# A change to a kernel

A Trainium2 kernel in raw Bass. Each change is traced through the code before it is run; then its result is given, and at the end why.

## The inputs

The reference program's inputs, by name, type and shape:

~~~text
L0_attn_query: float32 [1, 1024, 256]
L0_attn_w_q: float32 [256, 2048]
L0_attn_b_q: float32 [2048]
L0_attn_w_k: float32 [256, 2048]
L0_attn_b_k: float32 [2048]
L0_attn_w_v: float32 [256, 2048]
L0_attn_b_v: float32 [2048]
L0_attn_w_o: float32 [2048, 256]
L0_attn_b_o: float32 [256]
L0_ffn_gate_w: float32 [32, 256]
L0_ffn_gate_bias: float32 [32]
L0_ffn_w1: float32 [32, 256, 128]
L0_ffn_w2: float32 [32, 128, 256]
L0_ffn_w3: float32 [32, 256, 128]
L0_ffn_shared_gate: float32 [256, 256]
L0_ffn_shared_up: float32 [256, 256]
L0_ffn_shared_down: float32 [256, 256]
L0_c: float32 [1, 256]
L0_wmod: float32 [256, 1536]
L1_attn_Wqkv_w: float32 [4096, 256]
L1_attn_Wqkv_b: float32 [4096]
L1_attn_lambda_q1: float32 [128]
L1_attn_lambda_k1: float32 [128]
L1_attn_lambda_q2: float32 [128]
L1_attn_lambda_k2: float32 [128]
L1_attn_subln_w: float32 [256]
L1_attn_out_w: float32 [256, 2048]
L1_attn_out_b: float32 [256]
L1_ffn_gate_w: float32 [704, 256]
L1_ffn_up_w: float32 [704, 256]
L1_ffn_down_w: float32 [256, 704]
L1_ffn_gate_s: float32 [704]
L1_ffn_up_s: float32 [704]
L1_ffn_down_s: float32 [256]
L1_c: float32 [1, 256]
L1_wmod: float32 [256, 1536]
L2_attn_Wq: float32 [256, 256]
L2_attn_bq: float32 [256]
L2_attn_Wk: float32 [256, 256]
L2_attn_bk: float32 [256]
L2_attn_Wv: float32 [256, 256]
L2_attn_bv: float32 [256]
L2_attn_Wo: float32 [256, 256]
L2_attn_bo: float32 [256]
L2_ffn_w_gate: float32 [1024, 256]
L2_ffn_w_up: float32 [1024, 256]
L2_ffn_w_down: float32 [256, 1024]
L2_c: float32 [1, 256]
L2_wmod: float32 [256, 1536]
L3_attn_W_in: float32 [256, 256]
L3_attn_b_in: float32 [256]
L3_attn_W_gx: float32 [8, 32, 16]
L3_attn_b_gx: float32 [8, 16]
L3_attn_W_ga: float32 [8, 32, 16]
L3_attn_b_ga: float32 [8, 16]
L3_attn_a_real: float32 [128]
L3_attn_a_imag: float32 [128]
L3_attn_W_out: float32 [256, 256]
L3_attn_b_out: float32 [256]
L3_ffn_W_base: float32 [256, 256]
L3_ffn_b_base: float32 [256]
L3_ffn_router_W: float32 [8, 256]
L3_ffn_A: float32 [8, 16, 256]
L3_ffn_Bw: float32 [8, 256, 16]
L3_c: float32 [1, 256]
L3_wmod: float32 [256, 1536]
~~~

## The kernel

This version passes the check below. Parts that the changes do not touch are left out, as marked.

~~~python
from contextlib import ExitStack
import numpy as np
import concourse.bass as bass
from concourse import mybir
F32 = mybir.dt.float32
BF16 = mybir.dt.bfloat16
U32 = mybir.dt.uint32
I32 = mybir.dt.int32
ALU = mybir.AluOpType
ACT = mybir.ActivationFunctionType
AX_X = mybir.AxisListType.X
P = 128
# ... lines 13 to 22 left out
def carve(base, *shapes):
    at, parts = 0, []
    for shape in shapes:
# ... lines 26 to 30 left out
        elif len(shape) == 3:
# ... lines 32 to 34 left out
class Core:
    def __init__(self, nc, ctx):
        self.nc = nc
        self.ctx = ctx
        self.taken = {}
        sb, ps = self.sb, self.psum
        self.ps = ps("acc", [P, 8, BANK], F32)
# ... lines 42 to 85 left out
    def sb(self, name, shape, dt, ctx=None):
        return (ctx or self.ctx).enter_context(self.nc.sbuf_tensor(self.unique(name), shape, dt))
    def psum(self, name, shape, dt):
        return self.ctx.enter_context(self.nc.psum_tensor(name, shape, dt))
    def sem(self, name, ctx=None):
        return (ctx or self.ctx).enter_context(self.nc.semaphore(self.unique(name)))
# ... lines 92 to 95 left out
        self.core, self.n, self.s = core, n, core.norm_sems
        self.layer, self.which = divmod(n, 2)
# ... lines 98 to 100 left out
        core, s = self.core, self.s
# ... lines 102 to 107 left out
        core, s = self.core, self.s
# ... lines 109 to 112 left out
        core, s = self.core, self.s
# ... lines 114 to 117 left out
        core, s = self.core, self.s
# ... lines 119 to 125 left out
        core, s = self.core, self.s
# ... lines 127 to 136 left out
        self.core, self.layer, self.s = core, layer, core.norm_sems
# ... lines 138 to 143 left out
        core, s, cols, rows = self.core, self.s, self.cols, self.rows
# ... lines 145 to 159 left out
        core, s = self.core, self.s
# ... lines 161 to 164 left out
        core, s, cols = self.core, self.s, self.cols
# ... lines 166 to 170 left out
        core, s, rows = self.core, self.s, self.rows
        before = 5 * self.layer
# ... lines 173 to 179 left out
        dve.wait_ge(s["gate"], before + 3)
        dve.tensor_scalar(gate, gate, 0.25, None, ALU.max).then_inc(s["gate"], 1)
        dve.wait_ge(s["gate"], before + 4)
        dve.scalar_tensor_tensor(out=gate, in0=core.sgn[:], scalar=-1.0, in1=gate, op0=ALU.add, op1=ALU.mult).then_inc(s["gate"], 1)
    def load_next(self, sp, A):
        if self.layer + 1 < LAYERS:
            sp.wait_ge(self.s["rows"], self.layer + 1)
            sp.dma_start(self.core.wmod[:], A[f"wmod{self.layer + 1}"]).then_inc(self.core.s_wmod, 16)
def start(core, A):
    nc = core.nc
    norm = Norm(core, 0)
    mod = Modulation(core, 0, 4, 5)
# ... lines 192 to 198 stand in the diff
            sp.dma_start(core.x[:], A["x"]).then_inc(core.s_x, 16)
            sp.dma_start(core.wmod[:], A["wmod0"]).then_inc(core.s_wmod, 16)
            core.load_early(sp, A, 0)
            mod.load_next(sp, A)
        @block.gpsimd
        def _(pool):
            pool.memset(core.half_neg[:], -0.5).then_inc(s_const, 1)
            pool.memset(core.eps[:], LN_EPS).then_inc(s_const, 1)
            pool.memset(core.ident[:], 0.0).then_inc(s_const, 1)
            pool.memset(core.ident_bf[:], 0.0).then_inc(s_const, 1)
            pool.memset(core.causal_bf[:], 0.0).then_inc(s_const, 1)
            pool.wait_ge(s_const, 5)
# ... lines 211 to 243 left out
def attention_l0(core, A, norm):
# ... lines 245 to 249 left out
    x, ht, ps = core.x, core.ht, core.ps
# ... lines 251 to 253 left out
    before = [sum(chunks[:s]) for s in range(STEPS + 1)]
# ... lines 255 to 258 left out
    GROUPS = {3: (0, 1, "q0"), 4: (1, 1, "k1"), 5: (2, 1, "q1"), 6: (3, 1, "v0"), 7: (4, 1, "v1"),
# ... lines 260 to 262 left out
    FIRST = ((0, "k0"), (0, "q0"), (0, "k1"), (0, "q1"), (0, "v0"), (0, "v1"), (1, "k0"))
    NG, NF = len(GROUPS), len(FIRST)
    with ExitStack() as ctx:
# ... lines 266 to 278 left out
        bias_loaded = core.sem("bias_loaded", ctx)
        wo_loaded = core.sem("wo_loaded", ctx)
        projected = core.sem("projected", ctx)
        kept = core.sem("kept", ctx)
        scored = core.sem("scored", ctx)
        maxed = core.sem("maxed", ctx)
        exped = core.sem("exped", ctx)
        inverted = core.sem("inverted", ctx)
        normed = core.sem("normed", ctx)
        turned = core.sem("turned", ctx)
        turned_kept = core.sem("turned_kept", ctx)
        valued = core.sem("valued", ctx)
        att_kept = core.sem("att_kept", ctx)
# ... lines 292 to 302 stand in the diff
            sp.dma_start(wo[:], A["l0_wo"]).then_inc(wo_loaded, 16)
            sp.dma_start(bo[:], A["l0_bo"].to_broadcast([P, D])).then_inc(wo_loaded, 16)
            sp.wait_ge(projected, NF - 1)
            sp.dma_start(w[0][:], A["l0_wqkv"][2]).then_inc(w_sem[0], 16)
            with sp.Fori(0, PAIRS - 2) as p:
                sp.wait_ge(projected, p * NG + NF + index_of[1, "v1"] + 1)
                sp.dma_start(w[1][:], A["l0_wqkv"][bass.ds(2 * p + 3, 1)].rearrange("a p n -> (a p) n")).then_inc(w_sem[1], 16)
                sp.wait_ge(projected, p * NG + NF + index_of[0, "v1"] + 1)
                sp.dma_start(w[0][:], A["l0_wqkv"][bass.ds(2 * p + 4, 1)].rearrange("a p n -> (a p) n")).then_inc(w_sem[0], 16)
            sp.wait_ge(projected, (PAIRS - 2) * NG + NF + index_of[1, "v1"] + 1)
            sp.dma_start(w[1][:], A["l0_wqkv"][HEADS - 1]).then_inc(w_sem[1], 16)
            sp.wait_ge(att_kept, 4 * PAIRS + 1)
            core.load_arena(sp, A, 0)
# ... lines 316 to 323 stand in the diff
                        last = pe.matmul(W, w[b][:, (part * KT + k) * HD:(part * KT + k + 1) * HD], ht[:, k, c * BANK:c * BANK + BANK],
                                         start=(k == 0), stop=(k == KT - 1))
                else:
                    for j in range(4):
                        t = (4 * c + j) * P
                        for k in range(KT):
                            last = pe.matmul(W[:, j * P:j * P + P], ht[:, k, t:t + P], w[b][:, (part * KT + k) * HD:(part * KT + k + 1) * HD],
                                             start=(k == 0), stop=(k == KT - 1))
                last.then_inc(projected, 1)
            def scores(p, s):
                b, i = (s // TILES) % 2, s % TILES
                pe.wait_ge(exped, STEPS * p + s - 2 + 1 + CREDIT)
                n = causal_blocks(i) * P
# ... lines 337 to 351 left out
            def values(p, s):
# ... lines 353 to 355 left out
                for j in range(causal_blocks(i)):
                    if j % 4 == 0:
                        pe.wait_ge(turned_kept, PER_PAIR * p + before[s] + j // 4 + 1 + CREDIT)
                    last = pe.matmul(V[:, (i % 4) * P:(i % 4) * P + P], v[b][:, j, :], probs_t[:, s % 2, j, :],
                                     start=(j == 0), stop=(j == causal_blocks(i) - 1))
                last.then_inc(valued, 1)
            def pair(p, is_last):
                for s in range(1, STEPS + (not is_last)):
                    if s == TILES:
                        pe.wait_ge(kept, NG * p + NF + index_of[1, "q1"] + 1)
                    if s == STEPS:
                        pe.wait_ge(kept, NG * p + NF + index_of[0, "q1"] + 1)
                    scores(p, s)
                    transposes(p, s - 1)
                    if s in GROUPS and not (is_last and s >= TILES):
# ... lines 371 to 375 left out
                        group(b, what, NG * p + NF + j)
                    if s - 1 == 0:
                        pe.wait_ge(kept, NG * p + NF - 1)
                    if s - 1 == TILES:
                        pe.wait_ge(kept, NG * p + NF + index_of[1, "v1"] + 1)
# ... lines 381 to 384 left out
            for n, (b, what) in enumerate(FIRST):
                group(b, what, n)
                if n == 5:
                    pe.wait_ge(kept, 4)
# ... lines 389 to 395 left out
            pe.wait_ge(att_kept, 4 * PAIRS + 1)
            for i in range(TILES):
                if i >= 2:
                    pe.wait_ge(added, i - 1)
                for h in range(HEADS):
                    last = pe.matmul(S[i % 2][:, 0:D], att[:, h, i * P:i * P + P], wo[:, h, :],
                                     start=(h == 0), stop=(h == HEADS - 1))
                last.then_inc(outed, 1)
                if i >= 1:
                    norm.turn(pe, i - 1, T)
            norm.turn(pe, TILES - 1, T)
        @block.scalar
        def _(act):
# ... lines 409 to 414 stand in the diff
                                   ACT.Copy).then_inc(kept, 1)
                else:
                    act.activation(kt[b][:, c * BANK:c * BANK + BANK], W, ACT.Identity,
                                   bias=w[b][:, BIAS_K:BIAS_K + 1]).then_inc(kept, 1)
            def exps(p, s):
                n = causal_blocks(s % TILES) * P
                act.wait_ge(maxed, STEPS * p + s + 1)
                act.wait_ge(turned, turned_by(p, s - 2))
                act.activation(probs[:, s % 2, 0:n], S[s % 2][:, 0:n], ACT.Exp, bias=nmax[:, s % 2:s % 2 + 1],
                               accum_out=rsum[:, s % 2:s % 2 + 1]).then_inc(exped, 1)
            def pair(p, is_last):
                for s in range(1, STEPS + (not is_last)):
                    if s < STEPS:
# ... lines 428 to 430 left out
                    if s in GROUPS and not (is_last and s >= TILES):
                        j, b, what = GROUPS[s]
                        if what[0] != "q":
                            keep(b, what, NG * p + NF + j)
# ... lines 435 to 439 left out
            with act.Fori(0, PAIRS - 1) as p:
                pair(p, False)
            pair(PAIRS - 1, True)
            for i in range(TILES):
                norm.keep(act, i, T)
        @block.gpsimd
        def _(pool):
            for i in range(TILES):
                norm.root(pool, i)
        @block.vector
        def _(dve):
            dve.sem_inc(turned_kept, CREDIT)
# ... lines 452 to 457 stand in the diff
            def keep_att(p, s):
                dve.wait_ge(valued, STEPS * p + s + 1 + CREDIT)
                h, c = 2 * p + s // TILES, (s % TILES) // 4
                dve.tensor_scalar(att[:, bass.ds(h, 1), c * BANK:c * BANK + BANK].rearrange("p a t -> p (a t)"), V,
                                  bias_v[:, bass.ds(h, 1)], None, ALU.add).then_inc(att_kept, 1)
            def maxes(p, s):
                n = causal_blocks(s % TILES) * P
                dve.wait_ge(scored, STEPS * p + s + 1)
                dve.tensor_reduce(nmax[:, s % 2:s % 2 + 1], S[s % 2][:, 0:n], AX_X, ALU.max,
                                  negate=True).then_inc(maxed, 1)
            def scale_rows(p, s):
                n = causal_blocks(s % TILES) * P
# ... lines 470 to 484 left out
            def pair(p, is_last):
                for s in range(1, STEPS + (not is_last)):
# ... lines 487 to 490 left out
                    if s in GROUPS and GROUPS[s][2][0] == "q" and not (is_last and s >= TILES):
                        keep_q(GROUPS[s][1], GROUPS[s][2], NG * p + NF + GROUPS[s][0])
# ... lines 493 to 523 left out
EXPERTS, TOP, GROUPS_OF, TOP_GROUPS, GROUP = 32, 4, 4, 2, 8
# ... lines 525 to 531 left out
def moe(core, A, norm):
    nc = core.nc
    x, xn, ht, ps = core.x, core.xn, core.ht, core.ps
    with ExitStack() as moe_ctx:
# ... lines 536 to 540 left out
        picked = core.sb("picked", [P, TILES * TOP, D], F32, moe_ctx)
        wexp = [core.sb(f"wexp{r}", [P, 2 * 2 * KT * FFN + 2 * D], F32, moe_ctx) for r in range(RING)]
        loaded = [core.sem(f"e_loaded{r}", moe_ctx) for r in range(RING)]
        route(core, A, slots_in, idx, wk, shared, picked, wexp, loaded)
        experts(core, A, slots_in, slots_out, wexp, loaded)
        combine(core, slots_out, idx, wk, shared, picked, norm)
def route(core, A, slots_in, idx, wk, shared, picked, wexp, loaded):
    nc = core.nc
    x, xn, ht, ps = core.x, core.xn, core.ht, core.ps
    with ExitStack() as ctx:
# ... lines 551 to 581 left out
        zeroed = core.sem("zeroed", ctx)
        gated = core.sem("r_gated", ctx)
        sigmoid_done = core.sem("sigmoid_done", ctx)
        step = core.sem("route_step", ctx)
        chosen_done = core.sem("chosen_done", ctx)
        placed = core.sem("placed", ctx)
        idx_done = core.sem("idx_done", ctx)
        scattered = core.sem("scattered", ctx)
        upped = core.sem("upped", ctx)
        silued = core.sem("silued", ctx)
        hid_done = core.sem("hid_done", ctx)
        downed = core.sem("downed", ctx)
        shared_done = core.sem("shared_done", ctx)
# ... lines 595 to 601 stand in the diff
            for r in range(RING):
                sp.dma_start(wexp[r][:], A["l0_wexp"][r]).then_inc(loaded[r], 16)
            sp.wait_ge(const_done, 6)
            for q in range(4):
                sp.dma_start(slots_in.rearrange("(q p r) d -> q p (r d)", q=4, p=P)[q], zero[:]).then_inc(zeroed, 16)
            mod.load_next(sp, A)
            sp.wait_ge(zeroed, 64)
        @block.gpsimd
        def _(pool):
            pool.memset(zero[:], 0.0).then_inc(const_done, 1)
            pool.memset(earlier[:], 1.0).then_inc(const_done, 1)
            pool.memset(ones_bf[:], 1.0).then_inc(const_done, 1)
            pool.iota(iota_e[:], pattern=[[1, EXPERTS]], base=0, channel_multiplier=0,
                      allow_small_or_imprecise_dtypes=True).then_inc(const_done, 1)
            pool.memset(gsum[:], PAD).then_inc(const_done, 1)
# ... lines 617 to 623 stand in the diff
                for k in range(TOP):
                    j = i * TOP + k
                    pool.indirect_dma_start(out=slots_in, out_offset=bass.IndirectOffsetOnAxis(ap=idx[:, j:j + 1], axis=0),
                                            in_=xn[:, i, :], in_offset=None, bounds_check=SLOTS - 1,
                                            oob_is_err=False).then_inc(scattered, 16)
            pool.wait_ge(scattered, 16 * TILES * TOP)
        @block.tensor
        def _(pe):
            pe.wait_ge(core.arena_in, 16)
            for i in range(TILES):
                for k in range(KT):
                    last = pe.matmul(logits[:, i * EXPERTS:(i + 1) * EXPERTS], ht[:, k, i * P:i * P + P], gw[:, k, :],
                                     start=(k == 0), stop=(k == KT - 1))
# ... lines 637 to 680 left out
        def _(dve):
# ... lines 682 to 740 left out
                hidden(n)
            dve.wait_ge(placed, 1)
            for i in range(TILES):
                last = dve.tensor_tensor(prod[:, i, :, :], hot[:, i, :, :], where[:, i:i + 1, :].to_broadcast([P, TOP, EXPERTS]), ALU.mult)
            after(last)
            after(dve.tensor_reduce(pos4[:].rearrange("p t k -> p (t k)"), prod3, AX_X, ALU.add))
            after(dve.scalar_tensor_tensor(out=slot[:], in0=eidf[:], scalar=float(CAP), in1=pos4[:], op0=ALU.mult, op1=ALU.add))
            after(dve.tensor_scalar(late[:], pos4[:], float(CAP), DROPPED, ALU.is_ge, ALU.mult))
            dve.tensor_tensor(idx[:], slot[:].rearrange("p t k -> p (t k)"), late[:].rearrange("p t k -> p (t k)"), ALU.add).then_inc(idx_done, 1)
            after(dve.tensor_scalar(early[:], pos4[:], float(CAP), None, ALU.is_lt))
            dve.tensor_tensor(wk[:], s4[:].rearrange("p t k -> p (t k)"), early[:].rearrange("p t k -> p (t k)"), ALU.mult)
            mod.keep_cols(dve)
# ... lines 753 to 758 stand in the diff
    PAIRS = EXPERTS // 2
    ROUNDS = PAIRS // RING
    with ExitStack() as ctx:
        rows = [core.sb(f"rows{r}", [P, D], F32, ctx) for r in range(RING)]
        w13, w2 = zip(*(carve(wexp[r], (4, KT, FFN), (2, D)) for r in range(RING)))
        bt = [core.sb(f"bt{r}", [P, KT, P], F32, ctx) for r in range(2)]
        sil = [core.sb(f"sil{r}", [P, P], F32, ctx) for r in range(2)]
        hid = [core.sb(f"ehid{r}", [P, P], F32, ctx) for r in range(2)]
        res = [core.sb(f"res{r}", [P, D], F32, ctx) for r in range(RING)]
        rows_loaded = [core.sem(f"rows_loaded{r}", ctx) for r in range(RING)]
        turned = core.sem("e_turned", ctx)
        bt_kept = core.sem("bt_kept", ctx)
        upped = core.sem("e_upped", ctx)
        silued = core.sem("e_silued", ctx)
        hid_done = core.sem("e_hid", ctx)
        downed = core.sem("e_downed", ctx)
        res_kept = core.sem("res_kept", ctx)
        stored = [core.sem(f"e_stored{r}", ctx) for r in range(RING)]
        in_rows = slots_in.rearrange("(q p) d -> q p d", p=P)
        out_rows = slots_out.rearrange("(q p) d -> q p d", p=P)
        T = [ps[:, b, 0:D].rearrange("p (k t) -> p k t", k=KT) for b in range(2)]
# ... lines 780 to 786 stand in the diff
                for r in range(RING):
                    q = bass.ds(g * RING + RING + r, 1)
                    sp.wait_ge(downed, RING * g + r + 1 + CREDIT)
                    sp.dma_start(wexp[r][:], A["l0_wexp"][q].rearrange("a p n -> (a p) n")).then_inc(loaded[r], 16)
        @block.tensor
        def _(pe):
            pe.sem_inc(downed, CREDIT)
            pe.sem_inc(upped, CREDIT)
            def turn(g, r):
                q = RING * g + r
                pe.wait_ge(rows_loaded[r], 16 * (g + 1))
                pe.wait_ge(bt_kept, q - 2 + 1 + CREDIT)
                for k in range(KT):
# ... lines 800 to 820 left out
            def round_(g, is_last):
                for r in range(RING):
                    if r + 1 < RING:
                        turn(g, r + 1)
                    elif not is_last:
# ... lines 826 to 835 left out
        def _(act):
# ... lines 837 to 850 left out
            def round_(g, is_last):
                for r in range(RING):
                    if r + 1 < RING:
                        keep_turned(g, r + 1)
                    elif not is_last:
# ... lines 856 to 890 left out
        @block.gpsimd
        def _(pool):
            with pool.Fori(0, ROUNDS) as g:
                for r in range(RING):
                    q = g * RING + r
                    pool.wait_ge(res_kept, q + 1 + CREDIT)
                    pool.dma_start(out_rows[bass.ds(q, 1)].rearrange("a p n -> (a p) n"), res[r][:]).then_inc(stored[r], 16)
            for r in range(RING):
                pool.wait_ge(stored[r], 16 * ROUNDS)
def combine(core, slots_out, idx, wk, shared, picked, norm):
    nc = core.nc
    with ExitStack() as ctx:
        gathered = [core.sem(f"gathered{i}", ctx) for i in range(TILES // 2)]
# ... lines 904 to 910 stand in the diff
                if i >= LAG:
                    norm.root(pool, i - LAG)
                for k in range(TOP):
                    j = i * TOP + k
                    pool.indirect_dma_start(out=picked[:, j, :], out_offset=None, in_=slots_out,
                                            in_offset=bass.IndirectOffsetOnAxis(ap=idx[:, j:j + 1], axis=0),
                                            bounds_check=SLOTS - 1, oob_is_err=False).then_inc(gathered[i // 2], 16)
            for i in range(TILES - LAG, TILES):
                norm.root(pool, i)
        @block.tensor
        def _(pe):
            for i in range(TILES):
                norm.turn(pe, i, banks)
# ... lines 924 to 928 left out
        def _(dve):
            n = 0
            for i in range(TILES):
                if i % 2 == 0:
                    dve.wait_ge(gathered[i // 2], 2 * 16 * TOP)
                for k in range(TOP):
                    j = i * TOP + k
                    dve.scalar_tensor_tensor(out=shared[:, i, :], in0=picked[:, j, :], scalar=wk[:, j:j + 1],
# ... lines 937 to 950 left out
def attention_l1(core, A, norm):
    nc = core.nc
    GROUPS, HD, MAPS = 4, 128, 2
# ... lines 954 to 958 left out
    x, ht, ps = core.x, core.ht, core.ps
# ... lines 960 to 964 left out
    FIRST = [(None, "k", 0, 0), (0, "q", 0, 0), (None, "k", 0, 1), (0, "q", 0, 1), (0, "q", 1, 0), (0, "q", 1, 1),
             (None, "v", 0, 0)]
    NF = len(FIRST)
# ... lines 968 to 983 left out
    with ExitStack() as ctx:
# ... lines 985 to 1001 left out
        on = core.sb("on", [P, 2, VD], F32, ctx)
# ... lines 1003 to 1017 left out
        kept = core.sem("kept", ctx)
# ... lines 1019 to 1024 left out
        turned_kept = core.sem("turned_kept", ctx)
        valued = core.sem("valued", ctx)
        o_kept = core.sem("o_kept", ctx)
        squared = core.sem("squared", ctx)
        meaned = core.sem("meaned", ctx)
        rms_done = core.sem("rms_done", ctx)
        on_done = core.sem("on_done", ctx)
        outed = core.sem("outed", ctx)
        added = core.sem("added", ctx)
        bo_gated = core.sem("bo_gated", ctx)
        CREDIT = 2
        TURN_CREDIT = 6
        S = [ps[:, 0:2, :].rearrange("p a b -> p (a b)"), ps[:, 2:4, :].rearrange("p a b -> p (a b)")]
# ... lines 1038 to 1045 stand in the diff
            return NT * g + turn_index[kind, t, c]
        @block.sync
        def _(sp):
            def load(dst, name, g, sem):
                if isinstance(g, int):
                    sp.dma_start(dst[:], A[name][g]).then_inc(sem, 16)
                else:
                    sp.dma_start(dst[:], A[name][bass.ds(g, 1)].rearrange("a p n -> (a p) n")).then_inc(sem, 16)
            load(wq[1], "l1_wq", 1, q_loaded[1])
            sp.dma_start(osq[:].rearrange("p a b -> p (a b)"), A["l1_lambda"].to_broadcast([P, 4 * HD])).then_inc(lam_loaded, 16)
            sp.dma_start(subln[:], A["l1_subln"]).then_inc(lam_loaded, 16)
            sp.dma_start(wo[:], A["l1_wo"]).then_inc(wo_loaded, 16)
            sp.dma_start(bo[:], A["l1_bo"].to_broadcast([P, D])).then_inc(wo_loaded, 16)
            sp.wait_ge(kept, NF - 1)
            load(wq[0], "l1_wq", 2, q_loaded[0])
            with sp.Fori(0, GROUPS - 2) as g:
                sp.wait_ge(kept, order(g, 5, PLAN[5][0]) + 1)
                load(wkv, "l1_wkv", g + 1, kv_loaded)
                sp.wait_ge(kept, order(g, 8, PLAN[8][0]) + 1)
                load(wq[1], "l1_wq", 2 * g + 3, q_loaded[1])
                sp.wait_ge(kept, order(g, 12, PLAN[12][0]) + 1)
                load(wq[0], "l1_wq", 2 * g + 4, q_loaded[0])
            g = GROUPS - 2
            sp.wait_ge(kept, order(g, 5, PLAN[5][0]) + 1)
            load(wkv, "l1_wkv", g + 1, kv_loaded)
            sp.wait_ge(kept, order(g, 8, PLAN[8][0]) + 1)
            load(wq[1], "l1_wq", 2 * g + 3, q_loaded[1])
            sp.wait_ge(turned_kept, NT * GROUPS + CREDIT)
            core.load_arena(sp, A, 1)
        @block.tensor
# ... lines 1076 to 1083 stand in the diff
                        for kk in range(KT):
                            at = (MAPS * KT * HD) + kk * VD
                            last = pe.matmul(W[:, j * VD:(j + 1) * VD], ht[:, kk, t:t + P], wkv[:, at:at + VD],
                                             start=(kk == 0), stop=(kk == KT - 1))
                else:
                    w = wkv if part == "k" else wq[b]
                    for kk in range(KT):
                        at = (m * KT + kk) * HD
                        last = pe.matmul(W, w[:, at:at + HD], ht[:, kk, c * BANK:c * BANK + BANK],
                                         start=(kk == 0), stop=(kk == KT - 1))
                last.then_inc(projected, 1)
            def scores(g, s, m):
                b, i = (s // TILES) % 2, s % TILES
# ... lines 1097 to 1103 left out
            def turn(g, t):
                pe.wait_ge(mixed_done, STEPS * g + t + 1 + CREDIT)
                for c in range(chunks[t]):
                    n = turn_no(g, "p", t, c)
                    bank = turn_index["p", t, c] % 2
                    pe.wait_ge(turned_kept, n - 2 + 1 + CREDIT)
                    for j in range(4 * c, min(4 * c + 4, causal_blocks(t % TILES))):
                        last = pe.transpose(T[bank][:, (j % 4) * P:(j % 4) * P + P], mixed[:, t % 2, j * P:j * P + P],
                                            core.ident[:])
                    last.then_inc(turned, 1)
            def turn_out(g, t):
                n = turn_no(g, "o", t, 0)
                bank = turn_index["o", t, 0] % 2
                pe.wait_ge(on_done, STEPS * g + t + 1 + CREDIT)
                pe.wait_ge(turned_kept, n - 2 + 1 + CREDIT)
                for j in range(KT):
                    last = pe.transpose(T[bank][:, j * P:j * P + P], on[:, t % 2, j * P:j * P + P], core.ident[:])
# ... lines 1121 to 1129 left out
            def kv_group(g, is_last):
                for s in range(1, STEPS):
                    if s in (8, 12):
                        c = (s - 8) // 4
                        at = 6 if c == 0 else 8
                        pe.wait_ge(kept, order(g, at, PLAN[at][-1]) + 1)
                    if s == 4:
                        pe.wait_ge(kept, order(g, 3, PLAN[3][0]) + 1)
# ... lines 1138 to 1148 left out
                    if s - 1 == 0:
                        pe.wait_ge(kept, NG * g + NF)
                    if s - 1 in (2, 4, 6):
                        at = {2: 1, 4: 4, 6: 5}[s - 1]
                        pe.wait_ge(kept, order(g, at, PLAN[at][0]) + 1)
# ... lines 1154 to 1163 left out
                if not is_last:
                    pe.wait_ge(kept, order(g, 16, PLAN[16][1]) + 1)
# ... lines 1166 to 1172 left out
            for n, what in enumerate(FIRST):
# ... lines 1174 to 1176 left out
                if n == 4:
                    pe.wait_ge(kept, 4)
# ... lines 1179 to 1189 left out
                    last = pe.matmul(S[i % 2][:, 0:D], att[:, h, i * P:i * P + P], wo[:, h, :],
                                     start=(h == 0), stop=(h == 2 * GROUPS * KT - 1))
                last.then_inc(outed, 1)
                if i >= 1:
                    norm.turn(pe, i - 1, T)
            norm.turn(pe, TILES - 1, T)
        @block.scalar
        def _(act):
            act.sem_inc(exped, CREDIT)
            act.sem_inc(o_kept, 1)
            act.wait_ge(lam_step, 2)
            act.activation(lam[:, 2:4], lam[:, 0:2], ACT.Exp).then_inc(lam_exp, 1)
# ... lines 1202 to 1207 stand in the diff
                n = causal_blocks(s % TILES) * P
                act.wait_ge(maxed, MICRO * g + MAPS * s + m + 1)
                act.wait_ge(mixed_done, STEPS * g + s - 2 + 1 + CREDIT)
                act.activation(ex[:, s % 2, m, 0:n], S[m][:, 0:n], ACT.Exp, bias=nmax[:, s % 2, m:m + 1],
                               accum_out=rsum[:, s % 2, m:m + 1]).then_inc(exped, 1)
            def keep_o(g, t):
                act.wait_ge(valued, STEPS * g + t + 1 + CREDIT)
                act.wait_ge(on_done, STEPS * g + t - 2 + 1 + CREDIT)
                act.activation(o[:, t % 2, :], O, ACT.Copy).then_inc(o_kept, 1)
                act.wait_ge(o_kept, STEPS * g + t + 1 + 1)
                act.activation(osq[:, t % 2, :], o[:, t % 2, :], ACT.Square, scale=float(VD) ** -0.5,
                               accum_out=ssq[:, t % 2:t % 2 + 1]).then_inc(squared, 1)
# ... lines 1220 to 1262 left out
        def _(dve):
            dve.sem_inc(turned_kept, CREDIT)
            dve.sem_inc(mixed_done, CREDIT)
            dve.sem_inc(on_done, CREDIT)
            dve.wait_ge(lam_loaded, 32)
            for j in range(2):
                dve.tensor_tensor_reduce(out=lam_rows[:, 2 * j, :], in0=lam_rows[:, 2 * j, :], in1=lam_rows[:, 2 * j + 1, :],
                                         scale=1.0, scalar=0.0, op0=ALU.mult, op1=ALU.add,
                                         accum_out=lam[:, j:j + 1]).then_inc(lam_step, 1)
            dve.wait_ge(lam_exp, 1)
            dve.tensor_tensor(lam[:, 4:5], lam[:, 3:4], lam[:, 2:3], ALU.subtract).then_inc(lam_step, 1)
            dve.wait_ge(lam_step, 3)
            dve.tensor_scalar(lam[:, 5:6], lam[:, 4:5], -LAMBDA_INIT, None, ALU.add).then_inc(lam_step, 1)
            dve.wait_ge(lam_step, 4)
# ... lines 1277 to 1282 stand in the diff
                                      ALU.add, ALU.mult).then_inc(kept, 1)
                else:
                    dve.tensor_tensor(v[:, 2 * c:2 * c + 2, :], W.rearrange("p (t d) -> p t d", t=2),
                                      wkv[:, KV_BIAS + MAPS:].rearrange("p (a d) -> p a d", a=1).to_broadcast([P, 2, VD]),
                                      ALU.add).then_inc(kept, 1)
            def maxes(g, s):
                n = causal_blocks(s % TILES) * P
                for m in range(MAPS):
                    dve.wait_ge(scored, MICRO * g + MAPS * s + m + 1)
                    dve.tensor_reduce(nmax[:, s % 2, m:m + 1], S[m][:, 0:n], AX_X, ALU.max,
                                      negate=True).then_inc(maxed, 1)
            def turned_by(g, kind, t):
                if t >= 0:
# ... lines 1296 to 1364 left out
def swiglu(core, A, hidden, scaled, run, units_before, norm):
    nc = core.nc
    x, ht, ps = core.x, core.ht, core.ps
    sizes = [min(P, hidden - f) for f in range(0, hidden, P)]
    NF = len(sizes)
    TILES_BEFORE = TILES * run
    UNITS = [(c, f) for c in range(CHUNKS) for f in range(NF)]
    with ExitStack() as ctx:
        wg, wu, wd, *scales_of = carve(core.arena, (KT, hidden), (KT, hidden), (NF, D), *scaled * [(2, NF), (D,)])
        if scaled:
            scales, down_s = scales_of
        gate_row = core.sb("gate_row", [P, D], F32, ctx)
        sil = core.sb("sil", [P, 2, BANK], F32, ctx)
        hid = core.sb("hid", [P, CHUNKS, NF, BANK], F32, ctx)
        gated = core.sb("gated", [P, 2, D], F32, ctx)
        s = core.ffn_sems
# ... lines 1381 to 1387 stand in the diff
            mod.load_next(sp, A)
        @block.tensor
        def _(pe):
            def up(n):
                c, f = UNITS[n]
                m = sizes[f]
                if n >= 2:
                    pe.wait_ge(s["hid_done"], units_before + n - 1)
                for part, w in enumerate((wg, wu)):
                    for k in range(KT):
                        last = pe.matmul(ps[0:m, 2 * (n % 2) + part, :], w[:, k, f * P:f * P + m],
                                         ht[:, k, c * BANK:c * BANK + BANK], start=(k == 0), stop=(k == KT - 1))
                last.then_inc(s["upped"], 1)
            def down(c):
                pe.wait_ge(s["hid_done"], units_before + NF * (c + 1))
                for j in range(4):
# ... lines 1404 to 1406 left out
                    for f in range(NF):
                        m = sizes[f]
                        last = pe.matmul(OUT[i % 2], hid[0:m, c, f, j * P:j * P + P], wd[0:m, f, :],
                                         start=(f == 0), stop=(f == NF - 1))
# ... lines 1411 to 1416 left out
            for n in range(len(UNITS)):
                up(n)
                if n == NF + 1:
# ... lines 1420 to 1441 left out
        def _(dve):
# ... lines 1443 to 1473 left out
            for n in range(len(UNITS)):
                hidden_unit(n)
                if n == NF + 1:
# ... lines 1477 to 1484 left out
def attention_l2(core, A, norm):
# ... lines 1486 to 1490 left out
    x, ht, ps = core.x, core.ht, core.ps
    with ExitStack() as ctx:
# ... lines 1493 to 1508 left out
        kept = core.sem("kept", ctx)
# ... lines 1510 to 1514 left out
        normed = core.sem("normed", ctx)
        turned = core.sem("turned", ctx)
        turned_kept = core.sem("turned_kept", ctx)
        valued = core.sem("valued", ctx)
        att_kept = core.sem("att_kept", ctx)
        outed = core.sem("outed", ctx)
        gated_done = core.sem("gated_done", ctx)
        bo_done = core.sem("bo_done", ctx)
        CREDIT = 2
        TURN_CREDIT = 4
        S = [ps[:, 0:2, :].rearrange("p a b -> p (a b)"), ps[:, 2:4, :].rearrange("p a b -> p (a b)")]
        T = [ps[:, 4, :], ps[:, 5, :]]
# ... lines 1527 to 1533 stand in the diff
            sp.dma_start(bo[:], A["l2_bo"].to_broadcast([P, D])).then_inc(wo_loaded, 16)
            core.load_arena(sp, A, 2)
        @block.tensor
        def _(pe):
            pe.sem_inc(valued, CREDIT)
            pe.sem_inc(turned, TURN_CREDIT)
            pe.sem_inc(outed, 1)
            pe.wait_ge(core.early_in, 48)
            for n, (part, m, c) in enumerate(GROUPS):
                if n >= 4:
                    pe.wait_ge(kept, n - 3)
                W = ps[:, 4 + n % 4, :]
                if part < 2:
                    for k in range(KT):
                        last = pe.matmul(W, w[:, part, k, m * P:m * P + P], ht[:, k, c * BANK:c * BANK + BANK],
                                         start=(k == 0), stop=(k == KT - 1))
                else:
                    for j in range(2):
                        t = (2 * m + j) * P
                        for k in range(KT):
                            last = pe.matmul(W[:, j * D:j * D + D], ht[:, k, t:t + P], w[:, part, k, :],
                                             start=(k == 0), stop=(k == KT - 1))
                last.then_inc(projected, 1)
            pe.wait_ge(kept, len(GROUPS))
# ... lines 1558 to 1575 left out
            def values(g, u):
# ... lines 1577 to 1580 left out
                for j in range(TILES):
                    if j % 4 == 0:
                        pe.wait_ge(turned_kept, 2 * (STEPS * g + u) + j // 4 + 1 + CREDIT)
                    last = pe.matmul(V[r:r + HD, h // 2, :], v[:, j, h * HD:h * HD + HD], probs_t[:, u % 2, j, :],
# ... lines 1585 to 1609 left out
        def _(act):
            act.sem_inc(exped, CREDIT)
            act.wait_ge(core.early_in, 48)
            for n, (part, m, c) in enumerate(GROUPS):
# ... lines 1614 to 1616 left out
                act.wait_ge(kept, n)
                W = ps[:, 4 + n % 4, :]
                if part == 1:
                    act.activation(kt[:, m, c * BANK:c * BANK + BANK], W, ACT.Identity,
                                   bias=bias[:, 1, m:m + 1]).then_inc(kept, 1)
                else:
                    act.activation(v[:, 2 * m:2 * m + 2, :], W.rearrange("p (t d) -> p t d", t=2),
                                   ACT.Copy).then_inc(kept, 1)
# ... lines 1625 to 1629 left out
            def keep_att(g, t):
                act.wait_ge(valued, STEPS * g + HEADS * (t + 1) + CREDIT)
                act.wait_ge(outed, 2 * g + t - 1 + 1)
                for k in range(KT):
                    last = act.activation(att[:, t, k, :], V[:, k, :], ACT.Identity, bias=bias[:, 2, k:k + 1])
# ... lines 1635 to 1653 left out
        def _(dve):
# ... lines 1655 to 1657 left out
            for n, (part, m, c) in enumerate(GROUPS):
# ... lines 1659 to 1661 left out
                if n > 0:
                    dve.wait_ge(kept, n)
                dve.tensor_scalar(qt[:, m, c * BANK:c * BANK + BANK], ps[:, 4 + n % 4, :], bias[:, 0, m:m + 1], SCALE,
                                  ALU.add, ALU.mult).then_inc(kept, 1)
# ... lines 1666 to 1670 left out
            dve.wait_ge(kept, len(GROUPS))
            def copy_q(g, t):
                tile = 2 * g + t
                at = slice(tile * P, tile * P + P) if isinstance(g, int) else bass.ds(tile * P, P)
# ... lines 1675 to 1691 left out
            def add(g, t):
# ... lines 1693 to 1696 left out
                at = slice(tile, tile + 1) if isinstance(g, int) else bass.ds(tile, 1)
# ... lines 1698 to 1732 left out
def recurrence_l3(core, A, norm):
    nc = core.nc
    x, ht, ps = core.x, core.ht, core.ps
    FRAMES = TOKENS // FRAME
    with ExitStack() as ctx:
# ... lines 1738 to 1774 left out
        kept = core.sem("r_kept", ctx)
        gates = core.sem("r_gates", ctx)
        gated_act = core.sem("r_gated_act", ctx)
        step = core.sem("r_step", ctx)
        c_ready = core.sem("r_c_ready", ctx)
        a_exp = core.sem("r_a_exp", ctx)
        decayed = core.sem("r_decayed", ctx)
        angle = core.sem("r_angle", ctx)
        waved = core.sem("r_waved", ctx)
        squared = core.sem("r_squared", ctx)
        rooted = core.sem("r_rooted", ctx)
        half_done = core.sem("r_half", ctx)
        ready = core.sem("r_ready", ctx)
        keep_done = core.sem("r_keep", ctx)
        outed = core.sem("r_outed", ctx)
# ... lines 1790 to 1796 stand in the diff
            sp.dma_start(b_out[:], A["l3_bout"].to_broadcast([P, D])).then_inc(out_loaded, 16)
            core.load_arena(sp, A, 3)
        @block.gpsimd
        def _(pool):
            pool.memset(keep[:], 1.0).then_inc(keep_done, 1)
            pool.wait_ge(keep_done, 1)
            pool.memset(keep[:].rearrange("p (f n) -> p f n", n=FRAME)[:, :, 0:1], 0.0).then_inc(keep_done, 1)
            pool.memset(ones[:], 1.0).then_inc(keep_done, 1)
            pool.memset(base[:], 0.0).then_inc(keep_done, 1)
            for i in range(TILES):
                norm.root(pool, i)
        @block.tensor
        def _(pe):
# ... lines 1810 to 1816 left out
            pe.wait_ge(kept, KT)
# ... lines 1818 to 1836 left out
        def _(act):
            for m in range(KT):
                act.wait_ge(projected, 2 * m + 2)
                act.activation(xh[:, m, :], ps[:, 2 * m:2 * m + 2, :].rearrange("p a b -> p (a b)"), ACT.Identity,
                               bias=cols[:, m:m + 1]).then_inc(kept, 1)
# ... lines 1842 to 1946 left out
def lora_l3(core, A):
    nc = core.nc
    x, ht, ps = core.x, core.ht, core.ps
    E, R = 8, 16
    SCALING = 32.0 / R
    with ExitStack() as ctx:
# ... lines 1953 to 1956 left out
        which = core.sb("which", [P, TILES, 8], U32, ctx)
        which_f = core.sb("which_f", [P, TILES], F32, ctx)
        hot = core.sb("hot", [P, TILES, E], F32, ctx)
        picked = core.sb("l_picked", [P, TILES, P], F32, ctx)
        inner = core.sb("inner", [P, TILES, P], F32, ctx)
        gated = core.sb("gated", [P, 2, D], F32, ctx)
        iota_done = core.sem("iota_done", ctx)
        routed = core.sem("routed", ctx)
        step = core.sem("l_step", ctx)
        picked_done = core.sem("picked_done", ctx)
        turned = core.sem("l_turned", ctx)
        inner_kept = core.sem("inner_kept", ctx)
        outed = core.sem("l_outed", ctx)
# ... lines 1970 to 1976 stand in the diff
                      allow_small_or_imprecise_dtypes=True).then_inc(iota_done, 1)
        @block.tensor
        def _(pe):
            pe.wait_ge(core.arena_in, 64)
            for i in range(TILES):
                for k in range(KT):
                    last = pe.matmul(IN[i], ht[:, k, i * P:i * P + P], w_a[:, k, :], start=(k == 0), stop=(k == KT - 1))
                if i % 3 == 2 or i == TILES - 1:
                    last.then_inc(routed, 1)
            for i in range(TILES):
                pe.wait_ge(picked_done, i + 1)
                if i >= 2:
                    pe.wait_ge(inner_kept, i - 1)
                pe.transpose(ps[:, 3 + i % 2, 0:P], picked[:, i, :], core.ident[:]).then_inc(turned, 1)
# ... lines 1991 to 2004 left out
        def _(dve):
# ... lines 2006 to 2025 left out
            for i in range(TILES):
                dve.tensor_tensor(picked[:, i, :].rearrange("p (e r) -> p e r", e=E),
# ... lines 2028 to 2097 left out
    return np.broadcast_to(row.reshape(1, -1), (P, row.size))
def rows_by_partition(w):
    return w.reshape(-1, P, w.shape[1]).transpose(1, 0, 2)
def adaln_stack(nc, A, out):
    attention = (attention_l0, attention_l1, attention_l2, recurrence_l3)
    ffn = (moe, ffn_l1, ffn_l2)
    with ExitStack() as ctx:
        core = Core(nc, ctx)
        start(core, A)
        for layer in range(LAYERS):
            core.use_layer(layer)
            attention[layer](core, A, Norm(core, 2 * layer + 1))
            if layer + 1 < LAYERS:
# ... lines 2111 to 2117 stand in the diff
                sp.wait_ge(core.s_x, 32)
def kernel(**inputs):
    import concourse.bacc as bacc
    from concourse.bass_utils import run_bass_kernel_spmd
    nc = bacc.Bacc("TRN2", target_bir_lowering=False, num_devices=1)
    arrays = {f"in_{name}": array for name, array in pack(inputs).items()}
    A = {name[3:]: nc.dram_tensor(name, array.shape, mybir.dt.from_np(array.dtype), kind="ExternalInput").ap()
         for name, array in arrays.items()}
    out = nc.dram_tensor("out", (1, TOKENS, D), F32, kind="ExternalOutput").ap()
    adaln_stack(nc, A, out)
    r = run_bass_kernel_spmd(nc, [arrays], core_ids=[0])
    return r.results[0]["out"]
~~~

## The check

Each version is built for the chip and then run in the instruction-level simulator with its race detector on. The run must end, and the outputs must be finite and agree with the reference within bounds. A version can fail by a data race, a semaphore race, a deadlock, NaN or inf, wrong values, a read of memory that it has not written, or a refusal by the build. The simulator fills memory that was never written with NaN and refuses most reads of bytes that still belong to an earlier tile. The race detector takes semaphore waits and drains, with what follows from them, as order. Queue order serves between TensorE's matmuls and transposes, except in the row-tile case below; on another engine it does not order a compute instruction's write after an earlier compute instruction's read, whatever the distance. It also counts as data races, when nothing orders them, two engines on one PSUM bank and 32-partition quadrant, reads included; two matmuls from different row tiles of one tiling mode into one bank and quadrant; and two Pool instructions in which different Q7 cores both read or both write the same 16 partitions, the cores being counted from each operand's start partition. A wait on an engine's compute instruction covers its earlier compute instructions. Most reads of SBUF or PSUM bytes last written under another tensor's name are refused, padding included.

## Change 1, to the kernel above

~~~diff
--- before.py
+++ after.py
@@ -192,7 +192,7 @@
     banks = [core.ps[:, b, :] for b in range(2)]
     with ExitStack() as ctx:
         s_const = core.sem("s_const", ctx)
-        block = ctx.enter_context(nc.Block())
+        block = ctx.enter_context(nc.Block(no_gpsimd_drain=True))
         @block.sync
         def _(sp):
             sp.dma_start(core.craw[:], A["cond"]).then_inc(core.s_wmod, 16)
@@ -292,11 +292,13 @@
         outed = core.sem("outed", ctx)
         added = core.sem("added", ctx)
         bo_gated = core.sem("bo_gated", ctx)
-        block = ctx.enter_context(nc.Block())
+        block = ctx.enter_context(nc.Block(no_gpsimd_drain=True))
         S = [ps[:, 0:2, :].rearrange("p a b -> p (a b)"), ps[:, 2:4, :].rearrange("p a b -> p (a b)")]
         T = [ps[:, 4, :], ps[:, 5, :]]
         V = ps[:, 6, :]
         W = ps[:, 7, :]
+        def bank(n):
+            return V if isinstance(n, int) and n < NF and (NF - 1 - n) % 2 == 1 else W
         @block.sync
         def _(sp):
             sp.dma_start(bias_v[:], A["l0_bv"]).then_inc(bias_loaded, 16)
@@ -316,8 +318,11 @@
         @block.tensor
         def _(pe):
             def group(b, what, n):
-                if not isinstance(n, int) or n > 0:
+                if not isinstance(n, int) or n >= NF:
                     pe.wait_ge(kept, n)
+                elif n >= 2:
+                    pe.wait_ge(kept, n - 1)
+                W = bank(n)
                 part, c = "qkv".index(what[0]), int(what[1])
                 if part < 2:
                     for k in range(KT):
@@ -409,6 +414,9 @@
             act.sem_inc(exped, CREDIT)
             def keep(b, what, n):
                 act.wait_ge(projected, n + 1)
+                if isinstance(n, int) and 0 < n < NF:
+                    act.wait_ge(kept, n)
+                W = bank(n)
                 c = int(what[1])
                 if what[0] == "v":
                     act.activation(v[b][:, 4 * c:4 * c + 4, :], W.rearrange("p (t d) -> p t d", t=4),
@@ -452,6 +460,9 @@
             dve.sem_inc(att_kept, 1)
             def keep_q(b, what, n):
                 dve.wait_ge(projected, n + 1)
+                if isinstance(n, int) and 0 < n < NF:
+                    dve.wait_ge(kept, n)
+                W = bank(n)
                 c = int(what[1])
                 dve.tensor_scalar(qt[b][:, c * BANK:c * BANK + BANK], W, w[b][:, BIAS_Q:BIAS_Q + 1], SCALE,
                                   ALU.add, ALU.mult).then_inc(kept, 1)
@@ -595,7 +606,7 @@
         logits = ps[:, 0, 0:TILES * EXPERTS]
         where = ps[:, 1, 0:TILES * EXPERTS].rearrange("p (t e) -> p t e", t=TILES)
         mod = Modulation(core, 1, 6, 7)
-        block = ctx.enter_context(nc.Block())
+        block = ctx.enter_context(nc.Block(no_gpsimd_drain=True))
         @block.sync
         def _(sp):
             core.load_early(sp, A, 1)
@@ -617,7 +628,6 @@
             pool.wait_ge(const_done, 5)
             pool.affine_select(out=earlier[:], in_=earlier[:], compare_op=ALU.is_gt, fill=0.0, base=0,
                                pattern=[[1, P]], channel_multiplier=-1).then_inc(const_done, 1)
-            pool.memset(picked[:], 0.0)
             pool.wait_ge(zeroed, 64)
             pool.wait_ge(idx_done, 1)
             for i in range(TILES):
@@ -753,6 +763,7 @@
             mod.keep_rows(dve)
             for n in range(2, KT * CHUNKS):
                 hidden(n)
+            dve.memset(picked[:], 0.0)
 def experts(core, A, slots_in, slots_out, wexp, loaded):
     nc = core.nc
     ps = core.ps
@@ -780,7 +791,7 @@
         U = [ps[:, 2 + b, 0:2 * P].rearrange("p (w t) -> p w t", w=2) for b in range(2)]
         O = [ps[:, 4 + b, 0:D] for b in range(2)]
         CREDIT = 2
-        block = ctx.enter_context(nc.Block())
+        block = ctx.enter_context(nc.Block(no_gpsimd_drain=True))
         @block.sync
         def _(sp):
             with sp.Fori(0, ROUNDS - 1) as g:
@@ -904,7 +915,7 @@
         step = core.sem("c_step", ctx)
         banks = [core.ps[:, b, :] for b in range(2)]
         LAG = 4
-        block = ctx.enter_context(nc.Block())
+        block = ctx.enter_context(nc.Block(no_gpsimd_drain=True))
         @block.gpsimd
         def _(pool):
             for i in range(TILES):
@@ -1038,8 +1049,10 @@
         T = [ps[:, 4, :], ps[:, 5, :]]
         O = ps[:, 6, 0:VD]
         W = ps[:, 7, :]
+        def bank(n):
+            return ps[:, 6, :] if isinstance(n, int) and n < NF and (NF - 1 - n) % 2 == 1 else W
         MICRO = STEPS * MAPS
-        block = ctx.enter_context(nc.Block())
+        block = ctx.enter_context(nc.Block(no_gpsimd_drain=True))
         def order(g, s, what):
             return NG * g + NF + number[s, what]
         def turn_no(g, kind, t, c):
@@ -1076,8 +1089,11 @@
         def _(pe):
             def group(what, n):
                 b, part, c, m = what
-                if not isinstance(n, int) or n > 0:
+                if not isinstance(n, int) or n >= NF:
                     pe.wait_ge(kept, n)
+                elif n >= 2:
+                    pe.wait_ge(kept, n - 1)
+                W = bank(n)
                 if part == "v":
                     for j in range(2):
                         t = (2 * c + j) * P
@@ -1202,6 +1218,9 @@
             def keep_k(what, n):
                 b, part, c, m = what
                 act.wait_ge(projected, n + 1)
+                if isinstance(n, int) and 0 < n < NF:
+                    act.wait_ge(kept, n)
+                W = bank(n)
                 act.activation(k[m][:, c * BANK:c * BANK + BANK], W, ACT.Identity,
                                bias=wkv[:, KV_BIAS + m:KV_BIAS + m + 1]).then_inc(kept, 1)
             def exps(g, s, m):
@@ -1277,6 +1296,9 @@
             def keep(what, n):
                 b, part, c, m = what
                 dve.wait_ge(projected, n + 1)
+                if isinstance(n, int) and 0 < n < NF:
+                    dve.wait_ge(kept, n)
+                W = bank(n)
                 if part == "q":
                     dve.tensor_scalar(q[b][m][:, c * BANK:c * BANK + BANK], W,
                                       wq[b][:, MAPS * KT * HD + m:MAPS * KT * HD + m + 1], SCALE,
@@ -1381,7 +1403,7 @@
         mod = Modulation(core, norm.layer, 6, 7)
         OUT = [ps[:, b, 0:D] for b in (4, 5)]
         turn_banks = [ps[:, b, :] for b in (6, 7)]
-        block = ctx.enter_context(nc.Block())
+        block = ctx.enter_context(nc.Block(no_gpsimd_drain=True))
         @block.sync
         def _(sp):
             core.load_early(sp, A, norm.layer)
@@ -1527,7 +1549,7 @@
         V = ps[:, 6, 0:KT * P].rearrange("p (k q) -> p k q", k=KT)
         O = ps[:, 7, 0:D]
         GROUPS = [(part, m, c) for m in range(KT) for c in range(CHUNKS) for part in (0, 1)] + [(2, c, 0) for c in range(4)]
-        block = ctx.enter_context(nc.Block())
+        block = ctx.enter_context(nc.Block(no_gpsimd_drain=True))
         @block.sync
         def _(sp):
             sp.dma_start(wo[:], A["l2_wo"]).then_inc(wo_loaded, 16)
@@ -1790,7 +1812,7 @@
         added = core.sem("r_added", ctx)
         bo_done = core.sem("r_bo", ctx)
         turn_banks = [ps[:, b, :] for b in (4, 5)]
-        block = ctx.enter_context(nc.Block())
+        block = ctx.enter_context(nc.Block(no_gpsimd_drain=True))
         @block.sync
         def _(sp):
             sp.dma_start(w_out[:], A["l3_wout"]).then_inc(out_loaded, 16)
@@ -1970,7 +1992,7 @@
         added = core.sem("l_added", ctx)
         bo_done = core.sem("l_bo", ctx)
         IN = [ps[:, i // 3, (i % 3) * (P + E):(i % 3 + 1) * (P + E)] for i in range(TILES)]
-        block = ctx.enter_context(nc.Block())
+        block = ctx.enter_context(nc.Block(no_gpsimd_drain=True))
         @block.gpsimd
         def _(pool):
             pool.iota(iota[:], pattern=[[1, E]], base=0, channel_multiplier=0,
@@ -2111,7 +2133,7 @@
                 ffn[layer](core, A, Norm(core, 2 * layer + 2))
             else:
                 lora_l3(core, A)
-        with nc.Block() as block:
+        with nc.Block(no_gpsimd_drain=True) as block:
             @block.sync
             def _(sp):
                 sp.dma_start(out.rearrange("a (t p) d -> p (a t) d", p=P), core.x[:]).then_inc(core.s_x, 16)
~~~

### Trace

1. Inventory of the diff.
 - `nc.Block()` becomes `nc.Block(no_gpsimd_drain=True)` in start, attention_l0, route, experts, combine, attention_l1, swiglu, attention_l2, recurrence_l3, lora_l3 and the final store. This touches Pool's ordering at block ends.
 - attention_l0: new `bank(n)` picks V (bank 6) or W (bank 7). `group` waits `kept` at n-1 for 2 <= n < NF. `keep` and `keep_q` wait `kept` at n for 0 < n < NF.
 - route: `pool.memset(picked[:], 0.0)` is removed, and `dve.memset(picked[:], 0.0)` is added at the end of the vector program.
 - attention_l1: the same `bank(n)` (banks 6 and 7), with the same waits in `group`, `keep_k` and `keep`.

2. Banks in attention_l0. FIRST has seven entries, so NF = 7. `(NF - 1 - n) % 2 == 1` holds for n = 1, 3, 5, which use V. n = 0, 2, 4, 6 use W. Every n >= 7, and every register n, uses W.
 PE: groups 0 and 1 have no `kept` wait and use different banks. Group 2 waits kept 1, group 3 waits 2, group 4 waits 3, group 5 waits 4, group 6 waits 5. Group n reuses the bank of group n-2, whose keep is the (n-1)th increment, so each count is the needed one. Group 7 (in `pair`) reuses W of group 6 and waits kept 7, which includes keep 6.

3. Can `kept` reach a count through the wrong increment? ACT and DVE both increment it: n = 0 k0 ACT, 1 q0 DVE, 2 k1 ACT, 3 q1 DVE, 4 v0 ACT, 5 v1 ACT, 6 k0 ACT. With two groups in flight, keep 1 on DVE could finish before keep 0 on ACT. The line `act.wait_ge(kept, n)` and its DVE twin stop this: keep n starts only at kept >= n, so the increments form one chain. At n = 7 and beyond the keeps have no such wait, but `projected` n+1 follows `pe.wait_ge(kept, n)` in the group. Counts stay unambiguous across the seam.

4. Could the new keep waits make a cycle? In the old code group n waited kept n, so `projected` n+1 already implied kept n. Each new wait was an implied dependency before, and the PE waits are weaker. No new edge enters the graph, so a cycle would have existed before.

5. Do the weaker PE waits break something that leaned on `projected`? `sp.wait_ge(projected, NF - 1)` is followed by a load over w[0]. PE reads of w[0] are groups 0 to 5, all finished at projected 6. The keeps also read w[0]: `bias=w[b][:, BIAS_K...]` and `w[b][:, BIAS_Q...]`, for n = 0 to 3. Old order: projected 6 implied kept 5. New order: group 5 waited kept 4, so keeps 0 to 3 are done. Keeps 4 and 5 are v parts, `ACT.Copy` with no bias. The margin is exactly zero, and it holds. Later loads wait for projected counts at n >= NF, where the group wait is unchanged.

6. Readers of early results. After group 5, `pe.wait_ge(kept, 4)` precedes the early score work. Keeps 0 to 3 supply k0, q0, k1, q1 of head 0. This wait used to be implied by the group's own wait and now carries weight alongside group 5's own wait for 4. It suffices.

7. When does V get its proper use? `values(0, 0)` writes bank 6 after `if s - 1 == 0: pe.wait_ge(kept, NG * p + NF - 1)`, which is kept 6 at p = 0. Keep 5, the last reader of bank 6 in FIRST, is the sixth increment. So PE cannot write the bank while ACT reads it. S is banks 0-3 and T is 4-5, so neither meets bank 6. The pairings in flight are PE on one of banks 6/7 and the keep on the other, so no `PSUM_COLLISION` of the kind the Trainium skill's PSUM page describes (bank and quadrant) arises. A middle case, group 4 in W with keep 3 in V, confirms it.

8. attention_l1. FIRST: 0 k, 1 q, 2 k, 3 q, 4 q, 5 q, 6 v; NF = 7. Odd n use `ps[:, 6, :]`, a full bank, so 512-column outputs fit although O covers only VD columns. Keeps 0 and 2 are on ACT, the rest on DVE, chained as in step 3. The wq[0] load waits `kept` at NF - 1 = 6, covering keeps 0 to 5 and therefore groups 0 to 5; group 6 reads wkv. After group 4, `pe.wait_ge(kept, 4)` covers both maps of k and q. The first `values` into O follows `pe.wait_ge(kept, NG * g + NF)`, kept 7 at g = 0, past keep 5's read of bank 6. Group 7 waits kept 7.

9. Names. `W = bank(n)` makes W local, and it is assigned before use in each function. In attention_l1 `turn` and `turn_out` assign `bank` only in their own scope, so the closure seen by `group` is the new function. Other omitted scopes cannot be read.

10. The moved memset. Is `picked` touched elsewhere in route? The printed lines show only the memset. It is float32 in SBUF, legal on VectorE. In combine, Pool's indirect DMAs write `picked[:, j, :]` and DVE reads it after `gathered`. The DVE memset carries no increment, but the ends of the route and experts blocks order it. The flag names only the gpsimd drain, so the vector drain plus the barrier stands between it and the DMAs. Dropped tokens keep the zeros, so uninitialised rows do not appear. The old Pool memset had no semaphore; leaving it on Pool was the hazard, though the scatter follows it.

11. Pool work left undrained. The PSUM page warns that a sequencer instruction does not wait for the engine's completion, so a barrier without a drain leaves Pool work unordered unless some wait covers it. Checking each block:
 - route: last compute is the `affine_select` raising const_done to 6, and `sp.wait_ge(const_done, 6)` covers it and its predecessors. Scatters: `pool.wait_ge(scattered, 16 * TILES * TOP)`.
 - experts: stores are covered by `pool.wait_ge(stored[r], 16 * ROUNDS)`.
 - combine: gathers, 2*16*TOP per pair, are waited by DVE. `norm.root` comes last.
 - attention_l0 and recurrence_l3: `norm.root` for all tiles comes last. Its consumers lie in the Norm methods, whose bodies are left out; the normalisation needs the root before scaling, and a wait on the last root covers the keep, ones and base memsets.
 - lora_l3: one iota with `iota_done`; its wait is in omitted lines.
 - final block: no Pool work.

12. start: memsets for ident, ident_bf and causal_bf precede whatever stands in omitted lines 211 to 243. If a root or a wait at the end covers them, PE in attention_l0 may read them. The deciding lines are left out. The Pool programs of swiglu, attention_l1 and attention_l2 are likewise out of view. This is the residual risk.

13. Weighing. The printed bank rotation closes everywhere, with zero slack at w[0] and at bank 6. The riskiest new access is group 5 in bank 6 ahead of `values(0, 0)`, closed by `pe.wait_ge(kept, NG * p + NF - 1)`. The one printed Pool write without a semaphore was moved off Pool. If there were a failure it would most likely be a data race on a Pool result after an undrained block end. The forecast is a pass.

Verdict before the run: it passes the check (chance of passing: 84 in 100).

### Result

The version passed the check.

## Why change 1 passed

A near version failed with a data race:

~~~text
RaceCondition: Single-core race (core 0)
WRITE(picked) without proper synchronization with prior op WRITE(picked) which is Pool instruction #36, but this WRITE is only synchronized with Pool instructions through #35. The current op is SDMA packets on SWDGE queue 0 (qPoolDynamic) engines 0,1,2,3,4,5,6,7,8,9,10,11,12,13,14,15 (#48 on engine 0).
Prior Instruction I-2215 :  PL Memset out=[dt.float32@picked_set:[[8192, 128], [1, 8192]]] mode=Const constant=0 
[cut]
~~~

From that version to this one:

~~~diff
--- before.py
+++ after.py
@@ -629,5 +629,4 @@
             pool.affine_select(out=earlier[:], in_=earlier[:], compare_op=ALU.is_gt, fill=0.0, base=0,
                                pattern=[[1, P]], channel_multiplier=-1).then_inc(const_done, 1)
-            pool.memset(picked[:], 0.0)
             pool.wait_ge(zeroed, 64)
             pool.wait_ge(idx_done, 1)
@@ -765,4 +764,5 @@
             for n in range(2, KT * CHUNKS):
                 hidden(n)
+            dve.memset(picked[:], 0.0)
 def experts(core, A, slots_in, slots_out, wexp, loaded):
     nc = core.nc
~~~

The weak point was the zeroing of `picked`. In `combine`, `pool.indirect_dma_start(out=picked[:, j, :], ...)` writes the same bytes, and the two writes need an order.

The near version kept `pool.memset(picked[:], 0.0)`, which carries no increment. Its message names that Pool Memset, Pool instruction #36, against a write to `picked` by SDMA packets of `qPoolDynamic`, and says the DMA is synchronized with Pool only through #35. The printed waits fit this: `const_done` reaches 6 at the `affine_select` just before the memset, so `sp.wait_ge(const_done, 6)` stops one instruction short (likely #35). That the DMA is issued by Pool after the memset gave no order.

In the kernel before the change, `nc.Block()` without the flag protected the same line, by the Pool drain at the block's end. Here `dve.memset(picked[:], 0.0)` puts the write on an engine that `no_gpsimd_drain=True` does not name, so the ends of the route and experts blocks order it before the gathers. That reading of the flag is inferred from its name and the two runs; the builder is not printed.

The rule, from the check: order comes from semaphore waits and drains. The bank rotation holds because keep n waits for `kept` at n and group n waits for n-1.

On a chip. No chip run of this version is shown, and a pass in the simulator leaves that open.

The trace in hindsight. The forecast was right. Step 10 decided it, with step 11: the Pool memset had no increment, and without the Pool drain only a wait could order it. One remark in step 6 is false but harmless: in attention_l0 the `pe.wait_ge(kept, 4)` after group 5 gains no weight, because group 5 itself now waits for `kept` at 4 and so still implies it. The step's conclusion stands. The result settles step 10's inference that a vector drain and barrier still end the block, as far as the detector goes. It also settles the doubt of step 12 about the constants of `start` and the Pool programs out of view. Steps 11 and 12 rested on left-out lines for the `norm.root` consumers, the `iota_done` wait and lines 211 to 243; step 9 left the unseen scopes open.

To carry over. When `no_gpsimd_drain=True` is added to blocks, list each Pool read or write without an increment or after the last waited one, and find what orders it before the next conflicting access in a later block, DMAs issued by Pool included.
